# A change to a kernel

A Trainium2 kernel in raw Bass. Each change is traced through the code before it is run; then its result is given, and at the end why.

## The inputs

From the reference program:

~~~python
kernel_name = 'mk_conv_attn_hybrid_d2_conv_nchw128_r2_8d187c'
~~~

The reference program's inputs, by name, type and shape:

~~~text
x: float32 [4, 64, 32, 32]
L0_conv_gamma: float32 [64]
L0_conv_beta: float32 [64]
L0_conv_W_in: float32 [256, 64]
L0_conv_conv_w: float32 [128, 1, 4]
L0_conv_conv_b: float32 [128]
L0_conv_W_x: float32 [36, 128]
L0_conv_W_dt: float32 [128, 4]
L0_conv_b_dt: float32 [128]
L0_conv_A_log: float32 [128, 16]
L0_conv_D_skip: float32 [128]
L0_conv_W_out: float32 [64, 128]
L0_conv_W_p: float32 [64, 64]
L0_conv_b_p: float32 [64]
L0_conv_s1: float32 [1]
L0_conv_s2: float32 [1]
L1_attn_Wq: float32 [64, 64]
L1_attn_Wk: float32 [64, 64]
L1_attn_Wv: float32 [64, 64]
L1_ffn_ffn_w1: float32 [33, 19, 64, 256]
L1_ffn_ffn_b1: float32 [33, 19, 256]
L1_ffn_ffn_w2: float32 [33, 19, 256, 64]
L1_ffn_ffn_b2: float32 [33, 19, 64]
L1_ffn_wq: float32 [33, 19, 64, 64]
L1_ffn_wk: float32 [33, 19, 64, 64]
L1_ffn_wv: float32 [33, 19, 64, 64]
L1_ffn_wo: float32 [33, 19, 64, 64]
L1_ffn_attn_mask: bool [33, 19]
L1_ffn_ffn_mask: bool [33, 19]
~~~

## The kernel

This version passes the check below. Parts that the changes do not touch are left out, as marked.

~~~python
import concourse.bass as bass
from concourse import mybir
from contextlib import ExitStack
FP32 = mybir.dt.float32
BF16 = mybir.dt.bfloat16
I32 = mybir.dt.int32
U32 = mybir.dt.uint32
U8 = mybir.dt.uint8
ALU = mybir.AluOpType
ACT = mybir.ActivationFunctionType
AX = mybir.AxisListType
B, C, L = 4, 64, 1024
DI, NS, DR = 128, 16, 4
NSEQ = 2 * B
NSTEP, NOPS, HID = 33, 19, 256
XW = L + 4
HALF = 512
# ... lines 18 to 20 left out
SCALE = float(C) ** -0.5
IDN, PAIR, CEN, MEAN, CAUS, SELV, IOTA, PERM = 0, 128, 256, 384, 512, 640, 672, 744
CONSTW = PERM + C
MASKW = -(-NSTEP * NOPS // 4)
def atleast(eng, sem, value):
    if not isinstance(value, int) or value > 0:
        eng.wait_ge(sem, value)
def settle(eng, sem, value, passed):
    eng.wait_ge(sem, value)
    eng.sem_inc(passed, 1)
def build_scan(nc, w, inp, scr):
    ctx = ExitStack()
    with ctx:
        def sb(name, shape, dt=FP32):
            return ctx.enter_context(nc.sbuf_tensor(name, shape, dt))
        def ps(name, shape):
# ... lines 37 to 48 stand in the diff
        bc3 = [sb(f"bc3_{i}", [128, L], BF16) for i in range(2)]
        bcf = sb("bcf", [32, L])
        da = [sb(f"da_{i}", [DI, L]) for i in range(NDA)]
        hh = [sb(f"hh_{i}", [DI, L]) for i in range(NHH)]
        hc = [sb(f"hc_{i}", [DI, L]) for i in range(NHC)]
# ... lines 54 to 60 stand in the diff
        py = ps("py", [DI, L])
        b_full, dbu_done, da_done, scan_done = sem("b_full"), sem("dbu_done"), sem("da_done"), sem("scan_done")
        pooled_done, hc_done, hc_used = sem("pooled_done"), sem("hc_done"), sem("hc_used")
# ... lines 64 to 73 stand in the diff
        bb_in = [sem(f"bb_in{i}") for i in range(2)]
        ident, xs = w["cst"][:, IDN:IDN + 128], w["xs"]
        def half(h):
            return slice(h * HALF, (h + 1) * HALF)
        def pooled(u):
            return u % NS in POOLED
        def pool_count(u):
            return NP * (u // NS) + sum(1 for n in POOLED if n < u % NS)
        def own_count(u):
# ... lines 83 to 112 stand in the diff
        nat_x, nat_dt, conv_w, a_log = yg[0][0:DR, 128:256], yg[0][:, 256:260], yg[0][:, 260:264], yg[0][:, 264:280]
        vecs, svec = yg[0][0:6, 384:512], yg[0][0:2, 512:640]
        wdtT = yg[0][0:DR, 640:768]
        wpg, wpT = yg[0][:, 768:896], yg[0][:, 896:1024]
        sval = sb("sval", [2, 1])
        mixed_done, wp_out = sem("mixed_done"), sem("wp_out")
        a_in, bc0_full = sem("a_in"), [sem(f"bc0_full{h}") for h in range(2)]
# ... lines 120 to 131 left out
        scaled, turned, turn_out, s_spread, vec_used = sem("scaled"), sem("turned"), sem("turn_out"), sem("s_spread"), sem("vec_used")
# ... lines 133 to 138 left out
        xs_in = [sem(f"xs_in{s}") for s in range(NSEQ)]
        late_turned, late_out, wpg_done, wp_full = sem("late_turned"), sem("late_out"), sem("wpg_done"), sem("wp_full")
        sel_done, small_done = sem("sel_done"), sem("small_done")
        def xs_at(s):
# ... lines 143 to 149 stand in the diff
                pe.wait_ge(rs_done, h + 1)
            elif h == 0:
                pe.wait_ge(xs_in[s], 32)
            at = xs_at(s) + h * HALF
            nc.tensor.matmul(px[h][:, :], w["wca"][:, s % 2, :], xs[:, at + 3:at + 3 + HALF], start=True, stop=False)
            nc.tensor.matmul(px[h][:, :], w["wcb"][:, s % 2, :], xs[:, at + 1:at + 1 + HALF], start=False, stop=True).then_inc(px_full[h], 1)
# ... lines 156 to 162 stand in the diff
            pe.wait_ge(hi_done, 2 * s + h + 1)
            if s == 0:
                pe.wait_ge(sel_done, 4)
            pe.wait_ge(bcf_done, 2 * s + h + 1)
            nc.tensor.matmul(bc_at(s, h), w["less"][:, 0, :], bc3[s % 2][:, half(h)], start=False, stop=False,
                             skip_group_check=True).then_inc(px_full[h] if s else bc0_full[h], 1)
        def pe_bc_less_mid(pe, s, h):
            pe.wait_ge(mid_done, 2 * s + h + 1)
            nc.tensor.matmul(bc_at(s, h), w["less"][:, 1, :], bc3[s % 2][:, half(h)], start=False, stop=True,
# ... lines 172 to 178 stand in the diff
            pe.wait_ge(ln_done, 2 * s + h + 1)
            nc.tensor.matmul(px[h][:, :], ident, ex[:, half(h)], start=False, stop=False, skip_group_check=True)
# ... lines 181 to 187 stand in the diff
            if u >= UNITS or pooled(u):
                return
            q, n = divmod(u, NS)
            if n == 0:
                pe.wait_ge(lo_done, 2 * q + 2)
            atleast(pe, scan_done, u - 1)
            for h in range(2):
                last = nc.tensor.matmul(pb[u % 2][:, half(h)], w["sel"][:, n, :], bc3[q % 2][:, half(h)], start=True, stop=True)
            last.then_inc(b_full, 1)
        def pe_sum(pe, u):
# ... lines 198 to 201 left out
            for h in range(2):
                if n == 0:
                    atleast(pe, y_free, 2 * (q - 1) + h + 1)
                nc.tensor.matmul(py[:, half(h)], ident, hc[u % NHC][:, half(h)], start=(n == 0), stop=(n == NS - 1)).then_inc(hc_used, 1)
        def pe_skip(pe, q, h):
# ... lines 207 to 212 stand in the diff
        def pe_out_late(pe, b, h):
            pe.wait_ge(y_free, 2 * (2 * b + 1) + h + 1)
            for s in range(2):
# ... lines 216 to 223 stand in the diff
        late = [(nat[:, NP_, :], wpT), (nat[:, NQ, :], w["wq1"][:, :]), (nat[:, NK, :], w["wk1"][:, :]), (nat[:, NV, :], w["wv1"][:, :])]
        WDT = len(early)
        turns = early + [None] + mixed + later
        def turn_at(n, shape=(128, 128)):
            return pb[1][0:shape[0], (n % 2) * HALF:(n % 2) * HALF + shape[1]]
        def late_at(n):
            return pb[0][:, (n % 2) * HALF:(n % 2) * HALF + 128]
        def pe_turn(pe, n):
            if n == 0:
                pe.wait_ge(scaled, 4)
            if n == 2:
                pe.wait_ge(vec_in, 16 * 6)
            if n == 3:
                pe.wait_ge(act_w_in, 16 * 8)
            if n == WDT + 1:
                pe.wait_ge(mixed_done, 6)
            atleast(pe, turn_out, n - 1)
            if n == WDT:
                pe.wait_ge(turn_out, 4)
                nc.tensor.matmul(turn_at(n), nat_x, wdtT, start=True, stop=True).then_inc(turned, 1)
                return
            src, rows, to, _ = turns[n]
            if n == len(turns) - 1:
                pe.wait_ge(s_spread, 2)
            nc.tensor.transpose(turn_at(n, to.shape), src, cst[0:rows, IDN:IDN + rows]).then_inc(turned, 1)
# ... lines 249 to 271 left out
        def _(pe):
# ... lines 273 to 298 left out
                pe_bc_less_hi(pe, 0, h)
            for h in range(2):
# ... lines 301 to 307 stand in the diff
                q, n = divmod(u, NS)
                pe_b(pe, u + 1)
# ... lines 310 to 328 stand in the diff
                            pe_out_early(pe, q // 2 - 1, h)
                        if n == 14 + h:
# ... lines 331 to 333 left out
            for h in range(2):
                pe_out_early(pe, B - 1, h)
            for u in range(UNITS - LAG, UNITS):
                pe_sum(pe, u)
            for h in range(2):
# ... lines 339 to 346 stand in the diff
            nc.scalar.activation(bc3[s % 2][:, half(h)], bc_at(s, h), ACT.Copy).then_inc(hi_done, 1)
            if s:
                act.wait_ge(scr_in, 16 * s)
                nc.scalar.activation(bcf[:, half(h)], px[h][0:32, :], ACT.Copy).then_inc(bcf_done, 1)
        def act_mid(act, s, h):
            act.wait_ge(px_full[h], full(s, BHI))
            nc.scalar.activation(bc3[s % 2][64:128, half(h)], px[h][64:128, :], ACT.Copy).then_inc(mid_done, 1)
        def act_lo(act, s, h):
            act.wait_ge(px_full[h], full(s, BMID))
            nc.scalar.activation(bc3[s % 2][96:128, half(h)], px[h][96:128, :], ACT.Copy).then_inc(lo_done, 1)
            act.wait_ge(lo_done, 2 * s + h + 1)
            act.sem_inc(px_free[h], 1)
# ... lines 359 to 362 left out
        def act_one(act, s, h):
            act.wait_ge(d_read, 2 * s + h + 1)
            nc.scalar.activation(ex[:, half(h)], ex[:, half(h)], ACT.Exp, scale=-1.0).then_inc(e_done, 1)
            act.wait_ge(e_done, 2 * s + h + 1)
            nc.scalar.activation(px[h][:, :], ex[:, half(h)], ACT.Identity, bias=w["mone"][:, :], scale=-1.0).then_inc(one_done, 1)
        def act_ln(act, s, h):
            act.wait_ge(lost_done, 2 * s + h + 1)
            nc.scalar.activation(px[h][:, :], px[h][:, :], ACT.Ln, scale=-1.0).then_inc(ln_done, 1)
        def act_dt_out(act, s, h):
            act.wait_ge(px_full[h], full(s, ADD))
            atleast(act, scan_done, NS * (s - 1))
            if s == 1:
                for v in (4, 6):
                    act.wait_ge(xs_in[v], 32)
# ... lines 377 to 383 stand in the diff
            q, n = divmod(u, NS)
            if n == 0:
                act.wait_ge(dt_done, 2 * q + 2)
            if pooled(u):
                if u == 1:
                    act.wait_ge(lo_done, 2)
                atleast(act, scan_done, u - 1)
                to = pb[u % 2]
            else:
                k = own_count(u)
                if k >= NDA:
                    behind = next(v for v in range(u - NDA, -1, -1) if not pooled(v) and own_count(v) == k - NDA)
                    act.wait_ge(scan_done, behind + 1)
                to = da[k % NDA]
            nc.scalar.activation(to[:, :], dt[q % 2][:, :], ACT.Exp, scale=w["aneg"][:, n:n + 1]).then_inc(da_done, 1)
# ... lines 399 to 405 left out
        def _(act):
# ... lines 407 to 429 left out
            def raised(h):
# ... lines 431 to 434 left out
                nc.scalar.activation(xs[C:128, 4 + h * HALF:4 + (h + 1) * HALF], zn[0][0:C, half(h)], ACT.Identity,
                                     bias=w["bet"][0:C, :], scale=w["gam"][0:C, :]).then_inc(hi_set, 1)
# ... lines 437 to 442 left out
                inverse(0, h)
            for h in range(2):
# ... lines 445 to 456 stand in the diff
            for h in range(2):
                log(1, h)
            act.preload_act_table_set("exp_and_others")
            for h in range(2):
# ... lines 461 to 502 stand in the diff
                                           ALU.add, ALU.add).then_inc(lost_done, 1)
        def dve_dtu(dve, s, h):
            dve.wait_ge(dt_done, 2 * s + h + 1)
# ... lines 506 to 508 left out
                for v in (5, 7):
                    dve.wait_ge(xs_in[v], 32)
# ... lines 511 to 520 stand in the diff
                dve.wait_ge(dtu_done, 2 * q + 2)
            if pooled(u):
                dve.wait_ge(pooled_done, pool_count(u) + 1)
                decay, drive = pb[u % 2], dbu[pool_count(u) % NDB]
            else:
                k = own_count(u)
                dve.wait_ge(b_full, k + 1)
                nc.vector.tensor_tensor(pb[u % 2][:, :], pb[u % 2][:, :], dtu[q % 2][:, :], ALU.mult).then_inc(dbu_done, 1)
# ... lines 529 to 531 left out
            atleast(dve, hc_done, u - NHH + 1)
            nc.vector.tensor_tensor_scan(hh[u % NHH][:, :], decay[:, :], drive[:, :], 0.0,
                                         ALU.mult, ALU.add).then_inc(scan_done, 1)
        def dve_y(dve, q):
            for h in range(2):
# ... lines 537 to 545 stand in the diff
            dve.wait_ge(x_in[p], 16)
            for h in range(2):
                nc.vector.bn_stats(stats[:, p, h, :], w["xst"][:, p * L + h * HALF:p * L + (h + 1) * HALF]).then_inc(stats_done, 1)
# ... lines 549 to 583 left out
        def _(dve):
            dve_stats(dve, 0)
            dve.wait_ge(win_in, 16 * 2)
            for slot, lo, hi in ((NCA, 3, 2), (NCB, 1, 0)):
                for part, tap in ((0, lo), (1, hi)):
                    nc.vector.tensor_scalar(nat[:, slot, C * part:C * part + C], win[:, 0, :],
                                            conv_w[:, tap:tap + 1], None, ALU.mult).then_inc(scaled, 1)
            dve_group(dve, 0)
            dve_stats(dve, 1)
            for h in range(2):
                dve_normed(dve, 0, h)
# ... lines 595 to 601 stand in the diff
                dve_zn(dve, 0, h)
                dve_lowered(dve, h)
            for n in range(WDT + 1, WDT + 5):
# ... lines 605 to 612 stand in the diff
            nc.vector.tensor_copy(w["wp"][:, :], late_at(0)).then_inc(wp_out, 1)
            nc.vector.tensor_tensor(w["bp"][:, :], w["vcol"][:, 0, 5:6], pb[0][:, 128:129], ALU.add).then_inc(wp_out, 1)
            dve.wait_ge(a_exp, 1)
            nc.vector.tensor_scalar(w["aneg"][:, :], w["aneg"][:, :], -1.0, None, ALU.mult).then_inc(small_done, 1)
# ... lines 617 to 627 left out
            for u in range(UNITS):
                q, n = divmod(u, NS)
                if n == LAG and q > 0:
                    dve_y(dve, q - 1)
# ... lines 632 to 645 stand in the diff
            pool.wait_ge(c_in[u % NCC], 16 * (u // NCC + 1))
            if u < 2:
                for v in ((2,), (1, 3))[u]:
                    pool.wait_ge(xs_in[v], 32)
            atleast(pool, hc_used, 2 * (u - NHC + 1))
            nc.gpsimd.tensor_tensor(hc[u % NHC][:, :], hh[u % NHH][:, :], cc[u % NCC][:, :], ALU.mult).then_inc(hc_done, 1)
# ... lines 652 to 698 left out
                nc.gpsimd.tensor_scalar(aff[p][kind][:, :], zn[p][:, :], w["vcol"][:, kind, 3:4], w["vcol"][:, kind, 4:5],
                                        ALU.mult, ALU.add).then_inc(aff_done, 1)
# ... lines 701 to 738 left out
        def _(sp):
# ... lines 740 to 750 left out
            def spread(s):
                b, kind = s // 2, s % 2
                p, rows = b // 2, slice(C * (b % 2), C * (b % 2) + C)
# ... lines 754 to 771 left out
class Attention:
    GRP = T2C // 128
    def __init__(self, nc, ctx, w, causal):
        tag = "l1_" if causal else "ex_"
        def sb(name, shape):
            return ctx.enter_context(nc.sbuf_tensor(tag + name, shape, FP32))
        def ps(name, shape):
            return ctx.enter_context(nc.psum_tensor(tag + name, shape, FP32))
        def sem(name):
            return ctx.enter_context(nc.semaphore(tag + name))
        self.nc, self.w, self.causal = nc, w, causal
        self.qt, self.kt = sb("qt", [128, T2C]), sb("kt", [128, T2C])
        self.vv = sb("vv", [128, self.GRP, 2, C])
        self.p = [[sb(f"p_{a}{r}", [128, L]) for r in range(2)] for a in range(2)]
        self.pts = [[sb(f"pts_{a}{r}", [128, L]) for r in range(2)] for a in range(2)]
        self.rs = sb("rs", [128, 2, 128])
        self.nm, self.sm, self.rc = sb("nm", [128, 4]), sb("sm", [128, 4]), sb("rc", [128, 4])
        self.s = [ps(f"s_{r}", [128, L]) for r in range(2)]
        self.pt = ps("pt", [128, L])
# ... lines 791 to 793 left out
        self.s_full, self.nm_done, self.p_done = sem("s_full"), sem("nm_done"), sem("p_done")
        self.turned, self.pts_dve, self.pts_act = sem("turned"), sem("pts_dve"), sem("pts_act")
# ... lines 796 to 798 left out
        for sem, count in counts:
            eng.sem_inc(sem, count)
    def prime_pe(self, pe):
        for sem, count in ((self.q_full, 4), (self.k_full, 4), (self.v_full, 4), (self.s_full, 2 * self.GRP),
                           (self.turned, 4 * self.GRP), (self.o_full, self.GRP)):
            pe.sem_inc(sem, count)
    def prime_act(self, act):
        for sem, count in ((self.q_out, 4), (self.v_act, 2), (self.p_done, 2 * self.GRP), (self.pts_act, 2 * self.GRP), (self.rb_out, self.GRP)):
            act.sem_inc(sem, count)
    def prime_dve(self, dve):
        for sem, count in ((self.k_out, 4), (self.v_dve, 2), (self.nm_done, 2 * self.GRP), (self.pts_dve, 2 * self.GRP),
                           (self.rc_done, self.GRP), (self.o_out, self.GRP)):
            dve.sem_inc(sem, count)
    def output(self, dve, k, g, to):
        dve.wait_ge(self.rb_out, self.GRP * k + g + 1)
# ... lines 814 to 819 stand in the diff
    def halves_before(self, g):
        return sum(len(self.halves(v)) for v in range(g)) if self.causal else 2 * g
    def turns_done(self, k, g, r):
        return 4 * self.GRP * k + 2 * self.halves_before(g) + r * len(self.halves(g))
    def evacs_done(self, k, g):
        return 2 * self.GRP * k + self.halves_before(g)
# ... lines 826 to 835 left out
    def pe_project_v(self, pe, k, src, wv, quads):
        nc = self.nc
        for m in quads:
            atleast(pe, (self.v_dve, self.v_act)[m % 2], 2 * k + m // 2)
            for j in range(4):
                g = 4 * m + j
                last = nc.tensor.matmul((self.ob, self.rb)[m % 2][:, j * 128:(j + 1) * 128],
                                        src[:, g * 128:(g + 1) * 128], wv[:, :], start=True, stop=True)
            last.then_inc(self.v_full, 1)
    def act_project(self, act, k, chunks):
        for c in chunks:
            act.wait_ge(self.q_full, 4 * k + c + 1)
            self.nc.scalar.activation(self.qt[:, c * HALF:(c + 1) * HALF], self.pt[:, 0:HALF], ACT.Copy,
                                      scale=SCALE).then_inc(self.q_out, 1)
# ... lines 850 to 856 left out
    def dve_project(self, dve, k, chunks):
        for c in chunks:
            dve.wait_ge(self.k_full, 4 * k + c + 1)
            self.nc.vector.tensor_copy(self.kt[:, c * HALF:(c + 1) * HALF], self.pt[:, HALF:L]).then_inc(self.k_out, 1)
# ... lines 861 to 863 left out
            self.nc.vector.tensor_copy(self.values(m), self.ob[:, :].rearrange("p (g c) -> p g c", c=C)).then_inc(self.v_dve, 1)
    def pe_scores(self, pe, k, g):
# ... lines 866 to 888 stand in the diff
        pe.wait_ge(self.p_done, 2 * (self.GRP * k + g) + r + 1)
        if g == 0 and r == 0:
# ... lines 891 to 903 stand in the diff
        nc, p, bank = self.nc, g // 8, (self.ob, self.rb)[g % 2]
        if g == 0:
            pe.wait_ge(self.v_dve, 2 * k + 2)
            pe.wait_ge(self.v_act, 2 * k + 2)
        pe.wait_ge(self.rc_done, self.GRP * k + g + 1)
# ... lines 909 to 917 left out
        for j in range(n):
            for r in range(2):
                last = nc.tensor.matmul(bank[C * r:C * r + C, 0:128], self.vv[:, p * 8 + j, r, :],
                                        self.pts[g % 2][r][:, j * 128:(j + 1) * 128], start=(j == 0), stop=(j == n - 1))
        last.then_inc(self.o_full, 1)
    def pe_all(self, pe, k, src, src_wait, wq, wk, wv):
        for g in range(self.GRP):
            if g == 0:
                self.pe_project(pe, k, src, src_wait, wq, wk, (0, 1))
                self.pe_scores(pe, k, 0)
                self.pe_project_v(pe, k, src, wv, (0, 1))
# ... lines 929 to 939 stand in the diff
    def dve_max(self, dve, k, g, r):
# ... lines 941 to 947 stand in the diff
            dve.wait_ge(self.turned, self.turns_done(k, g, 0) + h + 1)
            atleast(dve, self.o_full, self.GRP * k + g - 1)
            self.nc.vector.tensor_copy(self.pts[g % 2][0][:, a:a + m], self.pt[:, a:a + m]).then_inc(self.pts_dve, 1)
    def dve_inverse(self, dve, k, g):
        dve.wait_ge(self.p_done, 2 * (self.GRP * k + g) + 2)
# ... lines 953 to 955 left out
    def dve_all(self, dve, k, finish):
        for g in range(self.GRP):
            if g == 0:
# ... lines 959 to 970 stand in the diff
            finish(dve, k, g)
    def act_exp(self, act, k, g, r):
        act.wait_ge(self.nm_done, 2 * (self.GRP * k + g) + r + 1)
        if g >= 2 or not self.causal:
# ... lines 975 to 987 stand in the diff
        atleast(act, self.o_out, self.GRP * k + g - 1)
        self.nc.scalar.activation(self.rs[:, g % 2, :], bank[:, 128:256], ACT.Copy).then_inc(self.rb_out, 1)
    def act_all(self, act, k):
# ... lines 991 to 1006 stand in the diff
def build_attend(nc, w, inp):
    ctx = ExitStack()
    with ctx:
        def sb(name, shape):
            return ctx.enter_context(nc.sbuf_tensor(name, shape, FP32))
        def sem(name):
            return ctx.enter_context(nc.semaphore(name))
# ... lines 1014 to 1023 left out
        NCH = T2C // HALF
# ... lines 1025 to 1028 left out
        def pe_norm(pe, call, src, ready, after=None):
            for c in range(NCH):
                ready(pe, c)
                nc.tensor.matmul(dev_at[c], w["cst"][:, CEN:CEN + 128], src[:, col(c)],
                                 start=True, stop=True).then_inc(ln_dev, 1)
            for c in range(NCH):
                pe.wait_ge(ln_sq, NCH * call + c + 1)
                nc.tensor.matmul(var_at[c], w["cst"][:, MEAN:MEAN + 128], sq[:, col(c)],
                                 start=True, stop=True).then_inc(ln_var, 1)
# ... lines 1038 to 1110 left out
def build_experts(nc, w, inp, out):
    ctx = ExitStack()
    with ctx:
        def sb(name, shape, dt=FP32):
            return ctx.enter_context(nc.sbuf_tensor(name, shape, dt))
        def sem(name):
            return ctx.enter_context(nc.semaphore(name))
# ... lines 1118 to 1131 left out
        NCH, GRP = T2C // HALF, Attention.GRP
# ... lines 1133 to 1137 left out
        def run(eng, attend, feed, select=None, end=None):
# ... lines 1139 to 1209 left out
        def _(pe):
# ... lines 1211 to 1218 left out
            def hidden(k, ka, c):
                pe.wait_ge(h_ffn, NCH * (k - 1) + NCH)
                pe.wait_ge(h_att, NCH * (ka - 1) + c + 1)
                for m, used in ((0, zh_act), (1, zh_dve)):
                    pe.wait_ge(used, 2 * (NCH * k + c))
                    for r in range(2):
                        rows = slice(C * r, C * r + C)
                        nc.tensor.matmul(at.s[r][:, col(m)], w1[rows, 128 * m:128 * m + 128], h[rows, col(c)],
                                         start=True, stop=True).then_inc(z1_full, 1)
            def feed(k, ka, e, j, b):
                pe.wait_ge(hid_loaded, HID_LOADS * k + HID_LOADS)
                hidden(k, ka, 0)
                for c in range(NCH):
# ... lines 1232 to 1238 left out
                    for m, made in ((0, zh_act), (1, zh_dve)):
                        pe.wait_ge(made, 2 * (NCH * k + c) + 2)
                        for r in range(2):
                            last = nc.tensor.matmul(at.pt[C * r:C * r + C, col(c % 2)], w2[:, m, :], zh[c % 2][r][m][:, :],
# ... lines 1243 to 1248 left out
                nc.tensor.transpose(at.ob[:, 0:128], h[:, 0:128], w["cst"][:, IDN:IDN + 128]).then_inc(row_full, 1)
# ... lines 1250 to 1328 left out
INPUTS = {"x": "x", "gamma": "L0_conv_gamma", "beta": "L0_conv_beta", "W_in": "L0_conv_W_in",
# ... lines 1330 to 1334 left out
          "wq": "L1_ffn_wq", "wk": "L1_ffn_wk", "wv": "L1_ffn_wv", "wo": "L1_ffn_wo",
          "attn_mask": "L1_ffn_attn_mask", "ffn_mask": "L1_ffn_ffn_mask"}
def program(nc, inp, out):
    ctx = ExitStack()
    with ctx:
# ... lines 1340 to 1346 stand in the diff
        with ExitStack() as scans:
            for name, shape in scan_only.items():
                w[name] = scans.enter_context(nc.sbuf_tensor("w_" + name, shape, FP32))
            w["sel"] = scans.enter_context(nc.sbuf_tensor("w_sel", [128, NS, 128], BF16))
# ... lines 1351 to 1394 left out
~~~

## The check

Each version is built for the chip and then run in the instruction-level simulator with its race detector on. The run must end, and the outputs must be finite and agree with the reference within bounds. A version can fail by a data race, a semaphore race, a deadlock, NaN or inf, wrong values, a read of memory that it has not written, or a refusal by the build. The simulator fills memory that was never written with NaN and refuses most reads of bytes that still belong to an earlier tile.

## Change 1, to the kernel above

~~~diff
--- before.py
+++ after.py
@@ -37,12 +37,12 @@
             return ctx.enter_context(nc.psum_tensor(name, shape, FP32))
         def sem(name):
             return ctx.enter_context(nc.semaphore(name))
-        POOLED = (1, 3, 6, 8, 10, 12, 14)
+        POOLED = (1, 4, 6, 8, 10, 12, 14)
         NP = len(POOLED)
         NHH, NHC, NCC, NDA, NDB, LAG = 4, 3, 4, 3, 2, 3
-        LAST, UNITS, SKIP_AT = NSEQ - 1, NS * NSEQ, 8
+        LAST, UNITS, SKIP_AT, AHEAD = NSEQ - 1, NS * NSEQ, 8, 1
         u2 = [sb(f"u2_{i}", [DI, L]) for i in range(2)]
-        gate = sb("gate", [DI, L])
+        gate = [sb(f"gate_{i}", [DI, L]) for i in range(2)]
         dt = [sb(f"dt_{i}", [DI, L]) for i in range(2)]
         dtu = [sb(f"dtu_{i}", [DI, L]) for i in range(2)]
         yg = [sb(f"yg_{i}", [DI, L]) for i in range(2)]
@@ -54,7 +54,6 @@
         cc = [sb(f"cc_{i}", [DI, L]) for i in range(NCC)]
         bb = [sb(f"bb_{i}", [DI, L]) for i in range(2 if NP else 0)]
         dbu = [sb(f"dbu_{i}", [DI, L]) for i in range(NDB if NP else 0)]
-        th = sb("th", [DI, L])
         ex, rl = sb("ex", [DI, L]), sb("rl", [DI, L])
         pb = [ps(f"pb_{i}", [DI, L]) for i in range(2)]
         px = [ps(f"px_{h}", [128, HALF]) for h in range(2)]
@@ -64,10 +63,10 @@
         y_free, xm_done = sem("y_free"), sem("xm_done")
         px_full = [sem(f"px_full{h}") for h in range(2)]
         px_free = [sem(f"px_free{h}") for h in range(2)]
-        x_act, u_done, hi_done, mid_done, lo_done, bcf_done = (
-            sem("x_act"), sem("u_done"), sem("hi_done"), sem("mid_done"), sem("lo_done"), sem("bcf_done"))
-        g_act, d_read, e_done, one_done, lost_done, ln_done, dt_done, dtu_done = (
-            sem("g_act"), sem("d_read"), sem("e_done"), sem("one_done"), sem("lost_done"),
+        u_done, hi_done, mid_done, lo_done, bcf_done = (
+            sem("u_done"), sem("hi_done"), sem("mid_done"), sem("lo_done"), sem("bcf_done"))
+        g_done, d_read, e_done, one_done, lost_done, ln_done, dt_done, dtu_done = (
+            sem("g_done"), sem("d_read"), sem("e_done"), sem("one_done"), sem("lost_done"),
             sem("ln_done"), sem("dt_done"), sem("dtu_done"))
         scr_in = sem("scr_in")
         c_in = [sem(f"c_in{i}") for i in range(NCC)]
@@ -83,30 +82,28 @@
             return u - pool_count(u)
         def outs_before(q):
             return max(0, (q - 1) // 2)
-        X, BC, BHI, BMID, DT, ADD = range(1, 7)
+        X, GATE, BC, BHI, BMID, DT, ADD = range(1, 8)
         def full(s, piece):
             if s == 0:
                 return {X: 1, DT: 2, ADD: 3}[piece]
-            return 7 * s - 4 + outs_before(s - 1) + piece
+            return 3 + 7 * (s - 1) + outs_before(s - 1) + piece
         def bc_at(s, h):
             return px[h][:, :] if s else pb[1][:, h * HALF:(h + 1) * HALF]
         def wait_bc(eng, s, h, piece):
             if s:
                 eng.wait_ge(px_full[h], full(s, piece))
             else:
-                eng.wait_ge(bc0_full[h], piece - X)
+                eng.wait_ge(bc0_full[h], piece - GATE)
         def full_gate(q):
-            return full(q + 1, 7) if q < LAST else full(q + 1, 1)
+            return full(q + 1, GATE if q < LAST else X)
         def full_out(b):
-            return full_gate(min(2 * b + 2, LAST)) + 1
-        def freed(s, piece):
-            return 4 * s - (2 if s else 0) + (outs_before(s - 1) if s else 0) + piece
-        def freed_gate(q):
-            return freed(q + 1, 3) if q < LAST else freed(q + 1, 0)
+            return full(2 * b + 3, ADD) + 1 if b < B - 1 else full_gate(LAST) + 1
+        def freed(s):
+            return 1 + 2 * (s - 1) + outs_before(s - 1) if s else 0
         def freed_out(b):
-            return freed_gate(min(2 * b + 2, LAST)) + 1
+            return freed(2 * b + 3) + 2 if b < B - 1 else freed(NSEQ)
         cst = w["cst"]
-        nat = gate[:, :].rearrange("p (s c) -> p s c", c=128)
+        nat = gate[1][:, :].rearrange("p (s c) -> p s c", c=128)
         NCA, NCB, NBC, NO, NP_, NQ, NK, NV = range(8)
         nat2 = da[1][:, 0:512].rearrange("p (s c) -> p s c", c=128)
         win = yg[0][:, 0:2 * C].rearrange("p (j c) -> p j c", j=2)
@@ -143,7 +140,7 @@
             return ((s % 2) * B + s // 2) * XW
         block = ctx.enter_context(nc.Block())
         def pe_x(pe, s, h):
-            atleast(pe, px_free[h], freed(s, 0))
+            atleast(pe, px_free[h], freed(s))
             if s == 0:
                 pe.wait_ge(lo_set, h + 1)
                 pe.wait_ge(hi_set, h + 1)
@@ -156,7 +153,9 @@
         def pe_bc(pe, s, h):
             pe.wait_ge(u_done, 2 * s + h + 1)
             if s:
-                pe.wait_ge(px_free[h], freed(s, 1))
+                pe.wait_ge(g_done, 2 * (s - 1) + h + 1)
+            else:
+                pe.wait_ge(turn_out, len(turns))
             nc.tensor.matmul(bc_at(s, h), w["wbc"][:, :], u2[s % 2][:, half(h)], start=True, stop=False,
                              skip_group_check=True).then_inc(px_full[h] if s else bc0_full[h], 1)
         def pe_bc_less_hi(pe, s, h):
@@ -172,7 +171,8 @@
                              skip_group_check=True).then_inc(px_full[h] if s else bc0_full[h], 1)
         def pe_dt(pe, s, h):
             pe.wait_ge(u_done, 2 * s + h + 1)
-            pe.wait_ge(px_free[h], freed(s, 2) if s else 1)
+            if s:
+                pe.wait_ge(px_free[h], freed(s) + 1)
             nc.tensor.matmul(px[h][:, :], w["wdt"][:, :], u2[s % 2][:, half(h)], start=True, stop=False,
                              skip_group_check=True).then_inc(px_full[h], 1)
         def pe_dt_add(pe, s, h):
@@ -181,7 +181,10 @@
             nc.tensor.matmul(px[h][:, :], ident, rl[:, half(h)], start=False, stop=True,
                              skip_group_check=True).then_inc(px_full[h], 1)
         def pe_gate(pe, q, h):
-            pe.wait_ge(px_free[h], freed_gate(q))
+            if q < LAST:
+                pe.wait_ge(u_done, 2 * (q + 1) + h + 1)
+            else:
+                pe.wait_ge(px_free[h], freed(NSEQ))
             at = xs_at(q) + h * HALF
             nc.tensor.matmul(px[h][:, :], w["wg"][:, q % 2, :], xs[0:C, at + 3:at + 3 + HALF], start=True, stop=True).then_inc(px_full[h], 1)
         def pe_b(pe, u):
@@ -207,6 +210,8 @@
             nc.tensor.matmul(py[:, half(h)], w["dskd"][:, :], u2[q % 2][:, half(h)], start=False, stop=False)
         def pe_out_early(pe, b, h):
             pe.wait_ge(px_free[h], freed_out(b))
+            if b == B - 1:
+                pe.wait_ge(g_done, 2 * LAST + h + 1)
             for s in range(2):
                 at = (s * B + b) * XW + 3 + h * HALF
                 nc.tensor.matmul(px[h][:, :], w["skip"][:, s, :], xs[0:C, at:at + HALF], start=(s == 0), stop=False)
@@ -216,8 +221,8 @@
                 last = nc.tensor.matmul(px[h][:, :], w["wo"][:, :], yg[s][:, half(h)], start=False, stop=(s == 1))
             last.then_inc(px_full[h], 1)
         early = [(nat[:, NCA, :], 128, w["wca"][:, 0, :], 1.0), (nat[:, NCB, :], 128, w["wcb"][:, 0, :], 1.0),
-                 (vecs[:, :], 6, w["vcol"][:, 0, :], 1.0), (nat_dt, 128, wdtT, 1.0), (nat[:, NBC, :], 128, w["wbc"][:, :], 0.5)]
-        later = [(win[:, 1, :], 128, w["wg"][:, 0, :], 1.0), (nat[:, NO, :], 128, w["wo"][:, :], 0.25),
+                 (vecs[:, :], 6, w["vcol"][:, 0, :], 1.0), (nat_dt, 128, wdtT, 1.0), (nat[:, NBC, :], 128, w["wbc"][:, :], 1.0)]
+        later = [(win[:, 1, :], 128, w["wg"][:, 0, :], 1.0), (nat[:, NO, :], 128, w["wo"][:, :], 1.0),
                  (svec, 2, w["scol"][:, :], 1.0)]
         mixed = [(nat2[:, 0, :], 128, w["wca"][:, 1, :], 1.0), (nat2[:, 1, :], 128, w["wcb"][:, 1, :], 1.0),
                  (nat2[:, 2, 0:C], 128, w["wg"][:, 1, :], 1.0), (nat2[0:6, 3, :], 6, w["vcol"][:, 1, :], 1.0)]
@@ -301,7 +306,6 @@
                 pe_dt_add(pe, 0, h)
             for h in range(2):
                 pe_bc_less_mid(pe, 0, h)
-            pe.wait_ge(small_done, 2)
             pe.wait_ge(sel_done, 5)
             pe_b(pe, 0)
             for u in range(UNITS):
@@ -310,19 +314,19 @@
                 pe_sum(pe, u - LAG)
                 for h in range(2):
                     if q < LAST:
-                        if n == 0 + h:
+                        if n == 0:
                             pe_x(pe, q + 1, h)
-                        if n == 2 + h:
+                        if n == 3:
                             pe_bc(pe, q + 1, h)
-                        if n == 3 + h:
+                        if n == 4:
                             pe_bc_less_hi(pe, q + 1, h)
-                        if n == 4 + h:
+                        if n == 6:
                             pe_bc_less_mid(pe, q + 1, h)
-                        if n == 5 + h:
+                        if n == 7:
                             pe_dt(pe, q + 1, h)
-                        if n == 9 + h:
+                        if n == 10 + h:
                             pe_dt_add(pe, q + 1, h)
-                    if n == 11 + h:
+                    if n == 1:
                         pe_gate(pe, q, h)
                     if q % 2 == 0 and q > 0:
                         if n == 13 + h:
@@ -339,8 +343,10 @@
                 pe_out_late(pe, B - 1, h)
         def act_x(act, s, h):
             act.wait_ge(px_full[h], full(s, X))
-            nc.scalar.activation(th[:, half(h)], px[h][:, :], ACT.Tanh, bias=w["hcb"][:, :], scale=0.5)
-            nc.scalar.activation(px[h][:, :], px[h][:, :], ACT.Identity, bias=w["cb"][:, :]).then_inc(x_act, 1)
+            if s >= 2:
+                act.wait_ge(hc_used, 2 * (NS * (s - 2) + SKIP_AT) + 2)
+                act.wait_ge(dtu_done, 2 * (s - 2) + h + 1)
+            nc.scalar.activation(u2[s % 2][:, half(h)], px[h][:, :], ACT.Silu, bias=w["cb"][:, :]).then_inc(u_done, 1)
         def act_hi(act, s, h):
             wait_bc(act, s, h, BC)
             atleast(act, b_full, own_count(NS * (s - 1)))
@@ -377,7 +383,8 @@
             nc.scalar.activation(dt[s % 2][:, half(h)], px[h][:, :], ACT.Copy).then_inc(dt_done, 1)
         def act_gate(act, q, h):
             act.wait_ge(px_full[h], full_gate(q))
-            nc.scalar.activation(th[:, half(h)], px[h][:, :], ACT.Tanh, scale=0.5).then_inc(g_act, 1)
+            atleast(act, y_free, 2 * (q - 2) + h + 1)
+            nc.scalar.activation(gate[q % 2][:, half(h)], px[h][:, :], ACT.Silu).then_inc(g_done, 1)
         def act_exp(act, u):
             if u >= UNITS:
                 return
@@ -445,12 +452,11 @@
                 raised(h)
             for h in range(2):
                 square(1, h)
-            act.preload_act_table_set("exp_and_others")
-            act.wait_ge(small_done, 1)
-            for h in range(2):
-                act_x(act, 0, h)
             act.wait_ge(a_in, 16)
             nc.scalar.activation(w["aneg"][:, :], a_log, ACT.Exp).then_inc(a_exp, 1)
+            for h in range(2):
+                act_x(act, 0, h)
+            act.preload_act_table_set("exp_and_others")
             for piece in (act_dt, act_one, act_hi, act_ln):
                 for h in range(2):
                     piece(act, 0, h)
@@ -461,42 +467,37 @@
                 inverse(1, h)
             for h in range(2):
                 act_dt_out(act, 0, h)
-            act.wait_ge(small_done, 2)
+            act.wait_ge(small_done, 1)
             act_exp(act, 0)
             for u in range(UNITS):
                 q, n = divmod(u, NS)
-                act_exp(act, u + 1)
+                if u == 0 or n != AHEAD + 1:
+                    act_exp(act, u + 1)
+                if n == AHEAD:
+                    act_exp(act, u + 2)
                 for h in range(2):
                     if q < LAST:
-                        if n == 1 + h:
+                        if n == 1:
                             act_x(act, q + 1, h)
-                        if n == 3 + h:
+                        if n == 4:
                             act_hi(act, q + 1, h)
-                        if n == 4 + h:
+                        if n == 5:
                             act_mid(act, q + 1, h)
-                        if n == 5 + h:
+                        if n == 6:
                             act_lo(act, q + 1, h)
-                        if n == 6 + h:
+                        if n == 8 + h:
                             act_dt(act, q + 1, h)
                             act_one(act, q + 1, h)
-                        if n == 9:
+                        if n == 10:
                             act_ln(act, q + 1, h)
-                        if n == 10 + h:
+                        if n == 11 + h:
                             act_dt_out(act, q + 1, h)
-                    if n == 12 + h:
+                    if n == 2:
                         act_gate(act, q, h)
                     if q % 2 == 0 and q > 0 and n == 15:
                         act_out(act, q // 2 - 1, h)
             for h in range(2):
                 act_out(act, B - 1, h)
-        def dve_u(dve, s, h):
-            dve.wait_ge(x_act, 2 * s + h + 1)
-            if s >= 2:
-                dve.wait_ge(hc_used, 2 * (NS * (s - 2) + SKIP_AT) + 2)
-            nc.vector.scalar_tensor_tensor(u2[s % 2][:, half(h)], th[:, half(h)], 1.0, px[h][:, :],
-                                           ALU.add, ALU.mult).then_inc(u_done, 1)
-            dve.wait_ge(u_done, 2 * s + h + 1)
-            dve.sem_inc(px_free[h], 1)
         def dve_lost(dve, s, h):
             dve.wait_ge(one_done, 2 * s + h + 1)
             nc.vector.scalar_tensor_tensor(ex[:, half(h)], px[h][:, :], 1.0, ex[:, half(h)],
@@ -511,10 +512,6 @@
             nc.vector.tensor_tensor(dtu[s % 2][:, half(h)], px[h][:, :], u2[s % 2][:, half(h)], ALU.mult).then_inc(dtu_done, 1)
             dve.wait_ge(dtu_done, 2 * s + h + 1)
             dve.sem_inc(px_free[h], 1)
-        def dve_gate(dve, q, h):
-            dve.wait_ge(g_act, 2 * q + h + 1)
-            nc.vector.scalar_tensor_tensor(gate[:, half(h)], th[:, half(h)], 1.0, px[h][:, :],
-                                           ALU.add, ALU.mult).then_inc(px_free[h], 1)
         def dve_unit(dve, u):
             q, n = divmod(u, NS)
             if n == 0:
@@ -537,9 +534,9 @@
                 dve.wait_ge(hc_used, 2 * NS * (q + 1) - 1 + h)
                 if q >= 2:
                     dve.wait_ge(px_full[h], full_out(q // 2 - 1))
-                nc.vector.tensor_tensor(yg[q % 2][:, half(h)], py[:, half(h)], gate[:, half(h)], ALU.mult).then_inc(y_free, 1)
+                nc.vector.tensor_tensor(yg[q % 2][:, half(h)], py[:, half(h)], gate[q % 2][:, half(h)], ALU.mult).then_inc(y_free, 1)
         def dve_turned(dve, n):
-            to, by = (w["wdt"][:, :], 0.5) if n == WDT else turns[n][2:]
+            to, by = (w["wdt"][:, :], 1.0) if n == WDT else turns[n][2:]
             dve.wait_ge(turned, n + 1)
             nc.vector.tensor_scalar(to, turn_at(n, to.shape), by, None, ALU.mult).then_inc(turn_out, 1)
         def dve_stats(dve, p):
@@ -595,7 +592,6 @@
             for n in range(WDT + 1):
                 dve_turned(dve, n)
             dve_group(dve, 1)
-            nc.vector.tensor_scalar(w["hcb"][:, :], w["cb"][:, :], 0.5, None, ALU.mult).then_inc(small_done, 1)
             for h in range(2):
                 dve_normed(dve, 1, h)
             for h in range(2):
@@ -605,8 +601,6 @@
                 dve_turned(dve, n)
             for n in range(WDT + 5, len(turns)):
                 dve_turned(dve, n)
-            for h in range(2):
-                dve_u(dve, 0, h)
             for n in range(len(late)):
                 dve_late(dve, n)
             dve.wait_ge(wp_full, 1)
@@ -632,14 +626,10 @@
                 dve_unit(dve, u)
                 for h in range(2):
                     if q < LAST:
-                        if n == 1 + h:
-                            dve_u(dve, q + 1, h)
-                        if n == 7 + h:
+                        if n == 9 + h:
                             dve_lost(dve, q + 1, h)
-                        if n == 10 + h:
+                        if n == 11 + h:
                             dve_dtu(dve, q + 1, h)
-                    if n == 12 + h:
-                        dve_gate(dve, q, h)
             dve_y(dve, LAST)
         def pool_hc(pool, u):
             pool.wait_ge(scan_done, u + 1)
@@ -814,6 +804,14 @@
         self.nc.vector.tensor_tensor(to, (self.ob, self.rb)[g % 2][:, 0:128], self.rs[:, g % 2, :], ALU.mult).then_inc(self.o_out, 1)
     def blocks(self, g):
         return g % 8 + 1 if self.causal else L // 128
+    def small(self, g):
+        return self.causal and 0 <= g < self.GRP and self.blocks(g) <= HALF // 128
+    def turn_start(self, g, r):
+        return HALF * r if self.small(g) else 0
+    def ahead(self, g):
+        return self.small(g) and self.small(g - 1)
+    def start(self, g):
+        return HALF if self.small(g) and g % 2 else 0
     def halves(self, g):
         n = 128 * self.blocks(g)
         return [(a, min(HALF, n - a)) for a in range(0, n, HALF)]
@@ -866,23 +864,23 @@
         nc, p, n = self.nc, g // 8, 128 * self.blocks(g)
         pe.wait_ge(self.q_out, 4 * k + g // 4 + 1)
         pe.wait_ge(self.k_out, 4 * k + 2 * p + (n - 1) // HALF + 1)
-        atleast(pe, self.p_done, 2 * (self.GRP * k + g))
-        plain = n - 128 if self.causal else n
+        atleast(pe, self.p_done, 2 * (self.GRP * k + (g - 1 if self.small(g) and self.small(g - 1) else g)))
+        plain, o = n - 128 if self.causal else n, self.start(g)
         for a in range(0, plain, HALF):
             m = min(HALF, plain - a)
             for r in range(2):
                 rows = slice(C * r, C * r + C)
-                last = nc.tensor.matmul(self.s[r][:, a:a + m], self.qt[rows, g * 128:(g + 1) * 128],
+                last = nc.tensor.matmul(self.s[r][:, o + a:o + a + m], self.qt[rows, g * 128:(g + 1) * 128],
                                         self.kt[rows, p * L + a:p * L + a + m], start=True, stop=True)
                 if not self.causal and a + m == n:
                     last.then_inc(self.s_full, 1)
         if self.causal:
             for r in range(2):
                 rows = slice(C * r, C * r + C)
-                nc.tensor.matmul(self.s[r][:, plain:n], self.qt[rows, g * 128:(g + 1) * 128],
+                nc.tensor.matmul(self.s[r][:, o + plain:o + n], self.qt[rows, g * 128:(g + 1) * 128],
                                  self.kt[rows, p * L + plain:p * L + n], start=True, stop=False, skip_group_check=True)
             for r in range(2):
-                nc.tensor.matmul(self.s[r][:, plain:n], self.w["cst"][:, IDN:IDN + 128], self.w["cst"][:, CAUS:CAUS + 128],
+                nc.tensor.matmul(self.s[r][:, o + plain:o + n], self.w["cst"][:, IDN:IDN + 128], self.w["cst"][:, CAUS:CAUS + 128],
                                  start=False, stop=True, skip_group_check=True).then_inc(self.s_full, 1)
     def pe_turn(self, pe, k, g, r):
         nc = self.nc
@@ -891,13 +889,17 @@
             pe.wait_ge(self.q_out, 4 * k + 4)
             pe.wait_ge(self.k_out, 4 * k + 4)
         for h, (a, m) in enumerate(self.halves(g)):
-            if r == 0:
-                before = self.halves_before(g - 1) + len(self.halves(g - 1)) if g else 0
-                atleast(pe, self.pts_act, 2 * self.GRP * k + before)
-            else:
+            if r == 0 and not (self.small(g) and self.small(g - 1)):
+                atleast(pe, self.pts_act, self.evacs_done(k, g))
+            if r == 0 and self.small(g - 1):
+                atleast(pe, self.pts_dve, self.evacs_done(k, g))
+            if r == 1 and self.small(g):
+                atleast(pe, self.pts_act, self.evacs_done(k, g))
+            if r == 1 and not self.small(g):
                 pe.wait_ge(self.pts_dve, self.evacs_done(k, g) + len(self.halves(g)))
+            o = self.turn_start(g, r)
             for j in range(a, a + m, 128):
-                last = nc.tensor.transpose(self.pt[:, j:j + 128], self.p[g % 2][r][:, j:j + 128],
+                last = nc.tensor.transpose(self.pt[:, o + j:o + j + 128], self.p[g % 2][r][:, j:j + 128],
                                            self.w["cst"][:, IDN:IDN + 128])
             last.then_inc(self.turned, 1)
     def pe_values(self, pe, k, g):
@@ -929,11 +931,17 @@
                 self.pe_project(pe, k, src, src_wait, wq, wk, (2, 3))
                 self.pe_project_v(pe, k, src, wv, (2, 3))
             else:
-                self.pe_scores(pe, k, g)
-                self.pe_turn(pe, k, g - 1, 1)
+                if not self.ahead(g):
+                    self.pe_scores(pe, k, g)
+                if not self.small(g - 1):
+                    self.pe_turn(pe, k, g - 1, 1)
             if g >= 2:
                 self.pe_values(pe, k, g - 2)
+            if self.ahead(g + 1):
+                self.pe_scores(pe, k, g + 1)
             self.pe_turn(pe, k, g, 0)
+            if self.small(g):
+                self.pe_turn(pe, k, g, 1)
         self.pe_turn(pe, k, self.GRP - 1, 1)
         self.pe_values(pe, k, self.GRP - 2)
         self.pe_values(pe, k, self.GRP - 1)
@@ -941,7 +949,7 @@
         dve.wait_ge(self.s_full, 2 * (self.GRP * k + g) + r + 1)
         atleast(dve, self.p_done, 2 * (self.GRP * k + g - 2) + r + 1)
         i = 2 * (g % 2) + r
-        self.nc.vector.tensor_reduce(self.nm[:, i:i + 1], self.s[r][:, 0:128 * self.blocks(g)], AX.X, ALU.max,
+        self.nc.vector.tensor_reduce(self.nm[:, i:i + 1], self.s[r][:, self.start(g):self.start(g) + 128 * self.blocks(g)], AX.X, ALU.max,
                                      negate=True).then_inc(self.nm_done, 1)
     def dve_turned(self, dve, k, g):
         for h, (a, m) in enumerate(self.halves(g)):
@@ -959,12 +967,16 @@
                 self.dve_project(dve, k, (0, 1))
             if g >= 3:
                 finish(dve, k, g - 3)
-            for r in range(2):
-                self.dve_max(dve, k, g, r)
+            if not self.ahead(g):
+                for r in range(2):
+                    self.dve_max(dve, k, g, r)
             if g == 0:
                 self.dve_project_v(dve, k, (0,))
                 self.dve_project(dve, k, (2, 3))
                 self.dve_project_v(dve, k, (2,))
+            if self.ahead(g + 1):
+                for r in range(2):
+                    self.dve_max(dve, k, g + 1, r)
             self.dve_turned(dve, k, g)
             self.dve_inverse(dve, k, g)
         for g in range(self.GRP - 3, self.GRP):
@@ -975,13 +987,14 @@
             act.wait_ge(self.turned, self.turns_done(k, g - 2, r) + len(self.halves(g - 2)))
             act.wait_ge(self.rc_done, self.GRP * k + g - 1)
         i, n = 2 * (g % 2) + r, 128 * self.blocks(g)
-        self.nc.scalar.activation(self.p[g % 2][r][:, 0:n], self.s[r][:, 0:n], ACT.Exp, bias=self.nm[:, i:i + 1],
+        self.nc.scalar.activation(self.p[g % 2][r][:, 0:n], self.s[r][:, self.start(g):self.start(g) + n], ACT.Exp, bias=self.nm[:, i:i + 1],
                                   accum_out=self.sm[:, i:i + 1]).then_inc(self.p_done, 1)
     def act_turned(self, act, k, g):
+        o = self.turn_start(g, 1)
         for h, (a, m) in enumerate(self.halves(g)):
             act.wait_ge(self.turned, self.turns_done(k, g, 1) + h + 1)
             atleast(act, self.o_full, self.GRP * k + g - 1)
-            self.nc.scalar.activation(self.pts[g % 2][1][:, a:a + m], self.pt[:, a:a + m], ACT.Copy).then_inc(self.pts_act, 1)
+            self.nc.scalar.activation(self.pts[g % 2][1][:, a:a + m], self.pt[:, o + a:o + a + m], ACT.Copy).then_inc(self.pts_act, 1)
     def act_inverse(self, act, k, g):
         bank = (self.ob, self.rb)[g % 2]
         act.wait_ge(self.o_full, self.GRP * k + g + 1)
@@ -991,16 +1004,22 @@
         for g in range(self.GRP):
             if g == 0:
                 self.act_project(act, k, (0, 1))
-            else:
+            elif not self.small(g - 1):
                 self.act_turned(act, k, g - 1)
-            for r in range(2):
-                self.act_exp(act, k, g, r)
+            if not self.ahead(g):
+                for r in range(2):
+                    self.act_exp(act, k, g, r)
             if g == 0:
                 self.act_project_v(act, k, (1,))
                 self.act_project(act, k, (2, 3))
                 self.act_project_v(act, k, (3,))
             if g >= 2:
                 self.act_inverse(act, k, g - 2)
+            if self.ahead(g + 1):
+                for r in range(2):
+                    self.act_exp(act, k, g + 1, r)
+            if self.small(g):
+                self.act_turned(act, k, g)
         self.act_turned(act, k, self.GRP - 1)
         self.act_inverse(act, k, self.GRP - 2)
         self.act_inverse(act, k, self.GRP - 1)
@@ -1340,7 +1359,7 @@
         shapes = {"cst": [128, CONSTW], "bp": [128, 1],
                   "eps": [128, 1], "mone": [128, 1], "wp": [128, 128], "wq1": [128, 128], "wk1": [128, 128], "wv1": [128, 128],
                   "xm2": [128, T2C], "xst": [128, T2C]}
-        scan_only = {"xs": [128, NSEQ * XW], "vcol": [128, 2, 6], "hcb": [128, 1],
+        scan_only = {"xs": [128, NSEQ * XW], "vcol": [128, 2, 6],
                      "scol": [128, 2], "aneg": [128, NS], "wca": [128, 2, 128], "wcb": [128, 2, 128], "wg": [C, 2, 128],
                      "wbc": [128, 128], "wdt": [128, 128], "wo": [128, 128], "dskd": [128, 128], "skip": [C, 2, 128]}
         w = {name: ctx.enter_context(nc.sbuf_tensor("w_" + name, shape, FP32)) for name, shape in shapes.items()}
~~~

### Trace

1. Hunks in order.
- POOLED trades unit 3 for unit 4. AHEAD is new, `gate` is a pair, and `th` goes.
- `x_act` and `g_act` go; `g_done` comes.
- Piece numbering gains GATE. `full`, `freed`, `full_gate`, `full_out` and `freed_out` are rewritten, and `nat` moves to gate[1].
- pe_x, pe_bc, pe_dt, pe_gate and pe_out_early get new waits on px banks.
- Turn scales become 1.0.
- PE loses `wait_ge(small_done, 2)`, and the unit slots move.
- act_x and act_gate become one Silu each. The prologue and the ACT loop are reordered.
- dve_u, dve_gate and `hcb` go; dve_y reads gate[q % 2].
- Attention: small groups use halves of `s` and `pt`, with scores, max and exp one group ahead.

2. Scale. Old u2 was (tanh+1)·x, which is 2·silu, and old gate likewise. The factors 0.5 on wbc and wdt and 0.25 on wo undid that. With Silu all become 1.0, and dskd times u2 halves along with dtu. The values agree. The Trainium skill's ScalarE page lists Silu as a function with scale and bias applied first.

3. px_full counts. For s=0: X, DT, ADD make 3. Each later s gives 7, plus one per out. full(1, X)=3+0+0+1=4, the fourth increment. full_out(0)=full(3, ADD)+1=3+14+0+7+1=25. By iterations 0 to 2: 3+21=24, and the out is the 25th. Last gate: full(8, X)=3+49+3+1=56, after 3+49+3=55 earlier ones; the last out is 57. These agree.

4. px_free counts. s=0 gives one, from dve_dtu; each later s gives act_lo and dve_dtu. freed(1)=1. freed(8)=1+14+3=18: seven lo, eight dtu, three outs. act_out's increment is not printed, but the old formulas also counted one per out. pe_dt waits freed(s)+1, the lo; dtu of that s cannot come earlier, since it needs DT.

5. Can px be overwritten early? pe_gate waits `u_done, 2 * (q + 1) + h + 1`, posted by the Silu that read X. pe_bc waits `g_done, 2 * (s - 1) + h + 1`, posted by the Silu that read the gate. pe_dt(0) no longer waits px_free, but u_done itself marks the read of X. The final pe_out_early adds g_done 15 and 16. Every reuse has its reader.

6. dve_y now reads a tile that ACT writes, with no g_done wait. Is that unordered? It waits `hc_used, 2 * NS * (q + 1) - 1 + h`. That value is posted by pe_sum of unit 16q+15, at PE step 16q+18. Before it, at n == 3 of iteration q, PE ran pe_bc(q+1, h) for both h, each after g_done 2q+h+1. Matmuls run in program order by the Trainium skill's TensorE page, so hc_used carries the gate write. For q=7, pe_out_early(B-1) waits g_done 15 and 16 before the sums of units 125 to 127, and the wait is 255+h. Ordered. In reverse, act_gate waits y_free for q-2.

7. u2. act_x(s≥2) waits hc_used past the skip of s-2 and `dtu_done, 2 * (s - 2) + h + 1`; the bc and dt matmuls of s-2 stand earlier on PE. dve_dtu reads u2 after dt_done, a later ACT instruction than the Silu.

8. The removed `small_done, 2` ordered pe_b(0) on pb[0] after DVE's reads of late_at(0) and column 128. What replaces it? pe_dt_add(0) stands just before, and waits ln_done, from act_ln, which waits lost_done. dve_lost(0) can only be called in lines 617 to 627, after those two DVE reads in the FIFO. Closed by `pe.wait_ge(ln_done, 2 * s + h + 1)`. For pb[1], pe_bc(0) now has `pe.wait_ge(turn_out, len(turns))`, 13 of 13.

9. Are wdt and wbc ready? In the old code u_done followed dve_turned(12), so pe_turn(12) must precede pe_bc(0) and pe_dt(0) on PE, and it waits turn_out 11. wdt is turn 5 and wbc is turn 4.

10. act_x(0) reads w["cb"] without small_done. Its defining line is left out; vcol is its likely home. gam and bet, read by the earlier hi_set activations, probably share it, and pe_x(0) waits hi_set. Which tiles alias u2[0] early is also unprinted.

11. small_done now has aneg as its first increment, and ACT waits 1. nat in gate[1] is read by prologue transposes, long before act_gate(1), whose px_full wait follows them on PE.

12. exp coverage. n=0 gives unit 1, n=1 gives 2 and 3, n=2 none, n=3 gives 4. Each appears once. Unit 16q+3 is own, index 9q+2; it waits index 9(q-1)+8, unit 15 before it, so scan_done 16q. ACT stops there at n=1 while PE may stand in pe_b(16q+2) at step 16q+1. The scan of 16q-1 has b_full from step 16q-2 and needs hc of 16q-5, whose ring needs sum 16q-8, already issued. It proceeds. Unit 4 on pb[0] waits scan_done 3, so unit 2 is done.

13. Slots in a middle iteration.
- PE bc 3 and ACT hi 4; PE hi 4 and ACT mid 5; PE mid 6 and ACT lo 6; PE dt 7 and ACT dt 8+h.
- DVE lost 9+h, ACT ln 10, PE add 10+h, ACT out 11+h, DVE dtu 11+h.
- PE at 10 waits ln(0), needing DVE step 9. exp(11) waits unit 5, and pe_b(11) was issued first. ln(1) needs DVE unit 10, whose exp came at ACT step 9. No cycle.

14. Attention, causal: small g are 0–3 and 8–11; ahead are 1–3 and 9–11. Scores(2) use the lower bank after p_done 2, exp(0) finished. Scores(3) use the upper bank after p_done 4. Scores(4) wait 8, and scores(9) wait 16. Max and exp use the same `start`. Different banks keep PE, DVE and ACT apart.

15. pt. turn(1,0) waits pts_dve 1 and turn(1,1) pts_act 1. turn(4,0) gets both waits at 4. turn(8,0) waits pts_act 12, and turn(8,1) the same. Order of `turned`: (g,0) then (g,1) throughout, so turns_done holds. p and sm: exp(g+1) waits turned of g-1 and rc_done g. nm: max(g+1) waits p_done of g-1.

16. Deadlock there. PE iteration 1 does scores(2), then turn(1,0), needing exp(1) and dve_turned(0). ACT did exp(1) in iteration 0 after max(1), which DVE issues before turned(0). ACT iteration 1 does exp(2), needing inverse(0), then turned(1). In iteration 2, turned(2) needs values(0), issued before. In iteration 8, exp(9) needs inverse(7), done in 7. The non-causal case gives small False everywhere, and evacs_done equals the old count.

17. SBUF: one 4 KiB gate added, th of 4 KiB removed, hcb gone.

18. No fault found. The riskiest access is dve_y's read of gate, closed by pe_bc's g_done wait ahead of the hc_used increment. What remains is the unprinted aliases and the definition of cb. Forecast: it should pass.

Verdict before the run: it passes the check (chance of passing: 82 in 100).

### Result

The version passed the check. It also gave the right result on a Trainium2 chip.

## Why change 1 passed

A near version failed with a data race:

~~~text
PsumBankConflict: PSUM bank conflict (core 0): PE WRITE(pb_1) and the earlier DVE READ(pb_1) both use PSUM bank 2, partitions 0-31, and nothing orders them: the earlier instruction is DVE instruction #37 and engine PE is only synchronized with DVE instructions through #35.
Prior Instruction I-1989 : DVE TensorScalarPtr wait:S[turned]>=13 out=[dt.float32@w_scol_set:[[2, 128], [1, 2]]] in=[dt.float32@pb_1_set:[[1024, 128], [1, 2]], 1] op0=AluOpType.mult reverse0=False op1=AluOpType.bypass reverse1=False apply_transpose=False is_tensor_scalar_addr=False is_scalar_tensor_tensor=False is_tensor_tensor_scan=False negate_second_output=False  update:S[turn_out]++1
[cut]
~~~

From that version to this one:

~~~diff
--- before.py
+++ after.py
@@ -155,4 +155,6 @@
             if s:
                 pe.wait_ge(g_done, 2 * (s - 1) + h + 1)
+            else:
+                pe.wait_ge(turn_out, len(turns))
             nc.tensor.matmul(bc_at(s, h), w["wbc"][:, :], u2[s % 2][:, half(h)], start=True, stop=False,
                              skip_group_check=True).then_inc(px_full[h] if s else bc0_full[h], 1)
~~~

The easiest place to break was the prologue hand-over of pb[1] from the weight turns to the first `pe_bc`. `turn_at(n)` and `bc_at(0, h)` both address pb[1]; the last turn, n = 12, sits in its first half, where `pe_bc(0, 0)` writes. In the kernel before change 1, `pe_bc` waited `u_done`, posted by `dve_u(0)`, which DVE ran after every `dve_turned`. That wait therefore also covered DVE's reads of the turns. Change 1 moves `u_done` to the Silu on ACT, and that cover is lost.

PE still knows DVE through `atleast(pe, turn_out, n - 1)`: before turn 12 it has seen 11 increments. The near version's message fits this. The read is DVE instruction #37, waiting `turned` >= 13 and writing scol, the last of the `turns`; PE is synchronized only through #35, two instructions earlier. The message does not print the PE instruction, which is likely `pe_bc(0, 0)`, because the only differing lines are its wait.

`pe.wait_ge(turn_out, len(turns))` supplies the order, since 5 + 1 + 4 + 3 = 13. The deciding rule is in the message, one PSUM bank with nothing ordering the accesses; the Trainium skill's PSUM page likewise calls for guarding by bank and quadrant.

The trace in hindsight. The forecast was right. Step 8 decided it: it set the new pb[1] wait at "13 of 13", the line whose absence the near version's run punishes. It gave it one sentence and did not say that `u_done` moving from DVE to ACT had made it necessary; step 9 noted the old order only for the weights. Step 10 rested on a guess about where `w["cb"]` lives and on unprinted aliases of u2[0]; step 4 relied on `act_out`'s unprinted increment, and step 8 on unprinted lines for where `dve_lost(0)` runs. The pass settles these for the simulator run, and the correct chip result agrees.

To carry over. When a semaphore's producer moves to another engine, list what else its waiters gained from the old engine's program order, such as earlier reads of a shared PSUM bank, and find a wait that now orders each.
